# A change to a kernel

A Trainium2 kernel in raw Bass. Each change is traced through the code before it is run; then its result is given, and at the end why.

## The inputs

From the reference program:

~~~python
kernel_name = 'mk_gps_d1_gnn_r32_6f88d7'
~~~

The reference program's inputs, by name, type and shape:

~~~text
x: float32 [625, 256]
src: int32 [20625]
dst: int32 [20625]
edge_attr_64: float32 [20625, 64]
L0_gnn_Wn: float32 [3, 256, 256]
L0_gnn_bn: float32 [3, 256]
L0_gnn_We: float32 [3, 64, 256]
L0_gnn_be: float32 [3, 256]
L0_gnn_Wc: float32 [3, 512, 256]
L0_gnn_bc: float32 [3, 256]
L0_gnn_gamma: float32 [3, 256]
L0_gnn_beta: float32 [3, 256]
L0_mix_t: float32 [4]
L0_mix_w_qkv: float32 [256, 384]
L0_mix_mem_kv: float32 [2, 4, 32, 4]
L0_mix_w_out: float32 [128, 256]
L0_mix_b_out: float32 [256]
L0_mix_g_out: float32 [256]
L0_mix_g_pre: float32 [256]
L0_ffn_w1s: float32 [255, 256]
L0_ffn_b1s: float32 [255]
L0_ffn_w2s: float32 [255, 256, 256]
L0_ffn_b2s: float32 [255, 256]
~~~

## The kernel

This version passes the check below. Parts that the changes do not touch are left out, as marked.

~~~python
import numpy as np
import concourse.bass as bass
from concourse import mybir
from contextlib import ExitStack
F32 = mybir.dt.float32
BF16 = mybir.dt.bfloat16
F16 = mybir.dt.float16
I32 = mybir.dt.int32
ALU = mybir.AluOpType
ACT = mybir.ActivationFunctionType
AX = mybir.AxisListType
N = 625
D = 256
TP = 128
NT = 5
R = NT * TP
LAST = N - 4 * TP
DE = 64
EC = DE + 2
EP = 125
EB = 2 * EP
NB = 83
EG = 6
NG = -(-NB // EG)
HR = 7
ED = 3
WX = 11
JX = WX * NT
BD = 92
E_AT = 7 * 512
E_CUT = 512 - WX + 1
E_TAIL = 6 * 512 + (N - 6 * BD) * NT
NL = 3
H, DH, MEM = 4, 32, 4
HID = H * DH
LEVELS = 8
NODES = 2 ** LEVELS - 1
LEAVES = 2 ** (LEVELS - 1)
WIN = 64
NW = 10
RING = 64
PAIRS = RING // 2
EARLY = 25
NS = 16
HEAD = 8
NLHS = 5
SUM_BANKS = (0, 1, 2, 3, 5, 6)
NSEC = 4
RU = 12
EPS_LN = 1e-5
EPS_NORM = 1e-12
SORTED = range(1, LEVELS)
ORDER = (6, 3, 1, 4, 7, 2, 5)
PLACE = {l: t for t, l in enumerate(ORDER)}
FIXED = {l: [n for n in range(2 ** l) if n < HEAD or n % 2] for l in SORTED}
MOVED = {l: 2 ** l - len(FIXED[l]) for l in SORTED}
UNITS = {l: MOVED[l] + NW - 1 for l in SORTED}
BASE = {l: sum(UNITS[m] for m in ORDER[:PLACE[l]]) for l in SORTED}
BASE2 = {l: sum(len(FIXED[m]) for m in ORDER[:PLACE[l]]) for l in SORTED}
PAIR0 = {l: sum(2 ** (m - 1) for m in ORDER[:PLACE[l]]) for l in SORTED}
U = sum(UNITS.values())
U2 = sum(len(f) for f in FIXED.values())
COLS = {l: slice(BASE[l], BASE[l] + UNITS[l]) for l in SORTED}
RR = 7
PMT_AT = ((7, 66), (2, 7), (2, 8), (5, 8), (5, 12))
HALF = ((0, 512), (512, R))
B2_AT = tuple((0, k) for k in range(9, 27, 4))
B2_LAG = 4
Z2_AT = ((4, 0), (7, 0), (5, 0), (4, D), (7, D))
TOP_V = (NW - 1) * WIN * 1025
TOP_PE = (RING - 1) * 4096 + (NW - 1) * D
TOP_E = 4095 * 4097
class Chain:
    def __init__(self, eng, sem):
        self.eng, self.sem, self.n = eng, sem, 0
    def __call__(self, ins):
        ins.then_inc(self.sem, 1)
        self.n += 1
    def wait(self):
        self.eng.wait_ge(self.sem, self.n)
def rows(i):
    return TP if i < NT - 1 else LAST
def graph_layer(nc, x, src, dst, edge, Wn, bn, We, be, Wc, bc, gamma, beta, w_qkv, mem_kv, w_out, b_out, g_out,
                g_pre, w1s, b1s, w2s, b2s, out):
    ctx = ExitStack()
    with ctx:
        def sem(name):
            return ctx.enter_context(nc.semaphore(name))
        def sb(name, shape, dt=F32):
            return ctx.enter_context(nc.sbuf_tensor(name, shape, dt))
        def part(region, at, p, *dims):
            n = int(np.prod(dims))
            names = "abcd"[:len(dims)]
            flat = region[0:p, at:at + n]
            if len(dims) == 1:
                return flat
            return flat.rearrange(f"p ({' '.join(names)}) -> p {' '.join(names)}", **dict(zip(names, dims)))
        def part16(region, at, p, dt, *dims):
            n = int(np.prod(dims))
            names = "abcd"[:len(dims)]
            flat = region[0:p, at:at + n // 2].bitcast(dt)
            if len(dims) == 1:
                return flat
            return flat.rearrange(f"p ({' '.join(names)}) -> p {' '.join(names)}", **dict(zip(names, dims)))
# ... lines 105 to 109 left out
        b1_b = sb("b1_b", [128, NODES])
        w1T = sb("w1T", [128, 2, 256])
# ... lines 112 to 114 left out
        ones = sb("ones", [128, 128])
# ... lines 116 to 159 left out
        reg_q = reg[:, 25768:]
# ... lines 161 to 163 left out
        hT = part(reg_w, 3072, 128, 2, R)
# ... lines 165 to 200 left out
        AT = part(reg_q, 0, 128, NT, R)
# ... lines 202 to 206 left out
        ET = part(reg_q, 7680, 66, R)
        c_row = part(reg_q, 8320, 128, R)
        heads = part(reg_w, 5120, 128, 6, WX - 1, NT)
        xf = part(reg_q, 0, 128, NT, D)
        rb = part(reg_q, 0, 128, NT, LEAVES)
        rest = part(reg_q, 1280, 128, NT, D)
        path = part16(reg_q, 1280, 128, BF16, NT, 256)
        leafb = path[:, :, LEAVES:2 * LEAVES]
        gw = part(reg_q, 2560, 128, NT, 256)
        logit = part(reg_q, 3840, 128, NT, 256)
        side = part16(reg_q, 5120, 128, BF16, NT, 256, 2)
        onpath = part(reg_q, 5720, 128, NT, 256)
        xp = part16(reg_q, 7000, 128, BF16, 3, NT, D)
# ... lines 220 to 239 left out
        acc2 = part(reg_w, 2880, 128, NW * D // 2)
# ... lines 241 to 246 left out
        ps = ctx.enter_context(nc.psum_tensor("ps", [128, 8, 512], F32))
        ps_flat = ps[:, :, :].rearrange("p b c -> p (b c)")
        in_idx, in_x, in_vec, in_we, in_bc, in_wq, in_mkv, in_wo, in_w1s, in_late = (
            sem(n) for n in ("in_idx", "in_x", "in_vec", "in_we", "in_bc", "in_wq", "in_mkv", "in_wo", "in_w1s",
                             "in_late"))
# ... lines 252 to 255 left out
        v_chain, s_chain, g_chain = sem("v_chain"), sem("s_chain"), sem("g_chain")
        x_pad, made = sem("x_pad"), sem("made")
        MADE = {n: i + 1 for i, n in enumerate((
# ... lines 259 to 264 left out
        var_r, s_rstd, xn_ready, p_xnT, s_hT, wq_ready = (sem(n) for n in (
            "var_r", "s_rstd", "xn_ready", "p_xnT", "s_hT", "wq_ready"))
        ss_ready, s_nrm, s16_ready, p_qkv, s_qkv = (sem(n) for n in ("ss_ready", "s_nrm", "s16_ready", "p_qkv", "s_qkv"))
        p_att, v_mkv, v_km, v_sub, s_exp = (sem(n) for n in ("p_att", "v_mkv", "v_km", "v_sub", "s_exp"))
        P_ATT = {n: i + 1 for i, n in enumerate(("mkv", "kT", "kmax", "context", "sums", "qT", "values"))}
# ... lines 270 to 276 left out
        AT_V = {b: n + 1 for n, b in enumerate((0, "heads", 2, 4, 6))}
        AT_S = {b: n + 1 for n, b in enumerate((1, 3, 5))}
        l_z2, l_z2e, l_y, l_st, l_r, l_sq, l_xh, l_t, l_hT = (sem(n) for n in (
            "l_z2", "l_z2e", "l_y", "l_st", "l_r", "l_sq", "l_xh", "l_t", "l_hT"))
        g_y, x1_ready = sem("g_y"), sem("x1_ready")
        x_cut, x_rest = sem("x_cut"), sem("x_rest")
        p_lg, lg_ready, s_gw, path_ready, v_gw, p_root, s_root, g_acc = (sem(n) for n in (
            "p_lg", "lg_ready", "s_gw", "path_ready", "v_gw", "p_root", "s_root", "g_acc"))
        p_cnt, v_cnt, p_pre, v_pre, p_rk, v_rank, v_Pm, p_gwT, s_gwT, p_b2, v_b2 = (sem(n) for n in (
            "p_cnt", "v_cnt", "p_pre", "v_pre", "p_rk", "v_rank", "v_Pm", "p_gwT", "s_gwT", "p_b2", "v_b2"))
        colp_ready, tabs_u, pool_tabs, below_ready = (sem(n) for n in ("colp_ready", "tabs_u", "pool_tabs", "below_ready"))
        TABS = {n: i + 1 for i, n in enumerate(("steps", "nodes", "addresses"))}
        p_sort, s_sort, p_rows, s_rows, p_spread, spread_read, xs_ready = (sem(n) for n in (
            "p_sort", "s_sort", "p_rows", "s_rows", "p_spread", "spread_read", "xs_ready"))
        lhs_full, used, lhs2_full, used2, cleared, added = (sem(n) for n in (
            "lhs_full", "used", "lhs2_full", "used2", "cleared", "added"))
        rdiag_ready, p_rr, s_rr, g_PmT, os_ready, p_fin, fin_ready = (sem(n) for n in (
            "rdiag_ready", "p_rr", "s_rr", "g_PmT", "os_ready", "p_fin", "fin_ready"))
        def loads_of(p):
            return (in_ring[p % NS], 16 * (p // NS + 1))
        def level_of(p):
            return [l for l in ORDER if PAIR0[l] <= p][-1]
        def last_step(p):
            l = level_of(p)
            if MOVED[l] == 0:
                return BASE[l] + UNITS[l]
            return BASE[l] + max(p - PAIR0[l] + 6, HEAD + 1)
        def blocks(g):
            return range(g * EG, min((g + 1) * EG, NB))
        def registers(ap, engine, top):
            _, values = nc.values_load_multi_w_load_instructions(
                ap, engines=[engine], min_val=0, max_val=top,
                skip_runtime_bounds_check_because="tables of columns that are clamped where they are made")
            return values
        def within(value, top):
            return nc.s_assert_within(value, 0, top,
                                      skip_runtime_bounds_check_because="fields of packed tables, clamped where they are made")
        block = ctx.enter_context(nc.Block())
        def edge_group(e, g):
            to, sem_ = raw[:, g % ED, :].rearrange("p (b c) -> p b c", b=EG), in_ed[g % ED]
            n = len(blocks(g)) - (g == NG - 1)
            frm = edge[g * EG * EB:(g * EG + n) * EB, :].rearrange("(b p c) f -> p b (c f)", p=EP, c=2)
            e.dma_start(to[0:112, 0:n, :], frm[0:112]).then_inc(sem_, 16)
            e.dma_start(to[112:EP, 0:n, :], frm[112:EP]).then_inc(sem_, 16)
            if g == NG - 1:
                last = edge[(NB - 1) * EB:(NB - 1) * EB + EP, :]
                e.dma_start(to[0:63, n, 0:DE], last[0:EP:2]).then_inc(sem_, 16)
                e.dma_start(to[63:EP, n, 0:DE], last[1:EP:2]).then_inc(sem_, 16)
        def raw_loaded(g):
            return (in_ed[g % ED], 32 * (g // ED + 1) + (32 if g == NG - 1 else 0))
        def at_bank(b):
            d0, d1 = (b * BD + (WX - 1 if b else 0)), min((b + 1) * BD, N)
            o = (d0 - b * BD) * NT
            return (AT[:, :, d0:d1].rearrange("p t d -> p d t"),
                    ps[:, b, o:o + (d1 - d0) * NT].rearrange("p (d t) -> p d t", t=NT))
        @block.sync
        def _(e):
            for j, v in ((1, dst), (0, src)):
                cut = (NB - 1) * EB
                e.dma_start(idxi[0:NB - 1, j, :], v[0:cut].rearrange("(g e) -> g e", e=EB)).then_inc(in_idx, 16)
                for h in range(2):
                    e.dma_start(idxi[NB - 1:NB, j, h * EP:(h + 1) * EP], v[cut:cut + EP].unsqueeze(0)).then_inc(in_idx, 16)
            e.dma_start(we, We.rearrange("l p d -> p l d")).then_inc(in_we, 16)
            for l in range(NL):
# ... lines 341 to 346 left out
            e.dma_start(w1[:, 0, :], w1s[0:128, :]).then_inc(in_w1s, 16)
            e.dma_start(w1[0:127, 1, :], w1s[128:NODES, :]).then_inc(in_w1s, 16)
            for g in range(NL, NG):
                if g >= ED:
                    e.wait_ge(er_ready, g - ED + 1)
                edge_group(e, g)
            e.dma_start(gamma_b[:, :], gamma[NL - 1].partition_broadcast(128)).then_inc(in_late, 16)
            e.dma_start(beta_b[:, :], beta[NL - 1].partition_broadcast(128)).then_inc(in_late, 16)
            e.dma_start(b1_b[:, :], b1s.partition_broadcast(128)).then_inc(in_late, 16)
            e.dma_start(b2t[:, 0, :], b2s[0:128, :]).then_inc(in_late, 16)
            e.dma_start(b2t[0:127, 1, :], b2s[128:NODES, :]).then_inc(in_late, 16)
            e.dma_start(w_root[:, :, :], w2s[0].rearrange("(k p) d -> p k d", p=128)).then_inc(in_late, 16)
            def pair(p):
                l = level_of(p)
                n0 = 2 ** l - 1 + 2 * (p - PAIR0[l])
                e.dma_start(ring[:, p % PAIRS, :].rearrange("p (n c) -> p n c", n=2),
                            w2s[n0:n0 + 2].rearrange("n (p k) d -> p n (k d)", p=128)
                            ).then_inc(in_ring[p % NS], 16)
            e.wait_ge(edges_end, 1)
            e.wait_ge(s_w1T, 1)
            for p in range((NODES - 1) // 2):
                if p == 23:
                    e.wait_ge(l_y, NT)
                if p == EARLY:
                    e.wait_ge(v_gw, 1)
                    e.wait_ge(s_root, NT)
                if p == EARLY + 5:
                    e.wait_ge(colp_ready, 1)
# ... lines 375 to 389 left out
        def _(e):
# ... lines 391 to 401 left out
            e.memset(e65[:, 65:66], 1.0).then_inc(made, 1)
            e.memset(ones[:, :], 1.0).then_inc(made, 1)
            c(e.iota(thr[:, 0:6], [[BD, 6]], base=BD, channel_multiplier=0, allow_small_or_imprecise_dtypes=True))
            e.memset(thr[:, 6:7], float(E_CUT)).then_inc(made, 1)
            e.iota(iota[:, :], [[1, R]], base=0, channel_multiplier=0,
                   allow_small_or_imprecise_dtypes=True).then_inc(made, 1)
            c(e.memset(below[:, :], 1.0))
            c.wait()
# ... lines 410 to 443 left out
            e.tensor_scalar(row65[:, :], row0[:, :], DE + 0.5, None, ALU.is_gt).then_inc(made, 1)
            e.wait_ge(xn_ready, NT)
            e.wait_ge(wq_ready, 2)
            e.tensor_tensor(xin[:, :, :], xin[:, :, :], acc[:, :, :], ALU.add).then_inc(g_xx, 1)
# ... lines 448 to 471 left out
            e.memset(AT[:, :, N:R], 0.0).then_inc(ET_ones, 1)
            e.wait_ge(in_late, 96)
            for i in range(NT):
                e.wait_ge(l_xh, (NL - 1) * NT + i + 1)
                c(e.tensor_tensor(y[:, i, :], xhat[:, i, :], gamma_b[:, :], ALU.mult))
                c.wait()
                e.tensor_tensor(y[:, i, :], y[:, i, :], beta_b[:, :], ALU.add).then_inc(g_y, 1)
            e.wait_ge(x1_ready, NT)
            e.wait_ge(xn_ready, 2 * NT)
            for q, parts in enumerate((slice(0, NT - 1), slice(NT - 1, NT))):
                e.wait_ge(x_cut, q + 1)
                e.tensor_tensor(rest[:, parts, :], xf[:, parts, :], xp[:, 0, parts, :], ALU.subtract).then_inc(x_rest, 1)
            for q, parts in enumerate((slice(0, NT - 1), slice(NT - 1, NT))):
                e.wait_ge(x_cut, q + 3)
                e.wait_ge(x_rest, q + 1)
                e.tensor_tensor(xp[:, 2, parts, :], rest[:, parts, :], xp[:, 1, parts, :], ALU.subtract).then_inc(x_rest, 1)
            e.wait_ge(p_root, 1)
            c(e.memset(acc2, 0.0))
            for i in range(NT):
                e.wait_ge(s_root, i + 1)
                e.tensor_tensor(acc[:, i, :], acc[:, i, :], root[:, i, :], ALU.add).then_inc(g_acc, 1)
            e.wait_ge(tabs_u, TABS["addresses"])
            c.wait()
            for l in ORDER:
                n = len(FIXED[l])
# ... lines 497 to 506 left out
        def _(e):
# ... lines 508 to 518 left out
            def features(g):
                if g == 0:
                    e.wait_ge(made, MADE["er_ones"])
                e.wait_ge(*raw_loaded(g))
                n = 2 * len(blocks(g)) - (g == NG - 1)
                e.copy(er[:, 2 * g * EG:2 * g * EG + n, 0:DE],
                       raw[:, g % ED, 0:n * DE].rearrange("p (n f) -> p n f", f=DE)).then_inc(er_ready, 1)
            def wn_T(l):
                e.wait_ge(p_wnT, l + 1)
                e.copy(WnT[:, l % 2, :, :], ps[:, 5, :].rearrange("p (f k) -> p f k", f=2)).then_inc(s_wnT, 1)
            def raug(l):
                e.wait_ge(p_raug, l + 1)
                e.copy(rhs_aug[:, l, :], ps[0:66, 6, 0:D]).then_inc(s_raug, 1)
            def w12(l):
                for k in range(2):
                    e.wait_ge(p_w12, 2 * l + k + 1)
                    e.copy(W12[:, k, l, :], ps[:, 4 + 3 * k, :]).then_inc(s_w12, 1)
            def z2_first(i):
                e.wait_ge(l_z2, i + 1)
                e.copy(z2_0[:, i, :], ps[:, Z2_AT[i][0], Z2_AT[i][1]:Z2_AT[i][1] + D]).then_inc(l_z2e, 1)
# ... lines 539 to 603 left out
            def at_part(b):
                at_to, at_frm = at_bank(b)
                e.copy(at_to, at_frm).then_inc(at_ready_s, 1)
            def c_part(n):
                c0, c1 = HALF[n]
                e.wait_ge(p_c, n + 1)
                e.copy(c_row[:, c0:c1], ps[:, 7, 0:c1 - c0]).then_inc(c_ready, 1)
            e.wait_ge(at_ready, AT_V["heads"])
            at_part(1)
# ... lines 613 to 616 left out
            for l in range(NL):
                if l > 0:
                    for i in range(NT):
                        e.wait_ge(l_z2, l * NT + i + 1)
                        e.copy(z2[:, i, :], ps[:, i, 0:D]).then_inc(l_z2e, 1)
                def relu(i):
                    e.wait_ge(l_t, l * NT + i + 1)
                    for k in range(2):
                        ins = e.activation(hT[:, k, i * TP:(i + 1) * TP], ps[:, 5 + i % 3, k * TP:(k + 1) * TP], ACT.Relu,
                                           bias=vecT[:, k, 9 + l:10 + l], scale=vecT[:, k, 6 + l:7 + l])
                        if k == 0:
                            c(ins)
                        else:
                            ins.then_inc(l_hT, 1)
# ... lines 631 to 635 left out
                if l < NL - 1:
                    relu(NT - 2)
                    relu(NT - 1)
            def cut(q, n, frm):
                i0, i1 = (0, NT - 1, NT)[n:n + 2]
                e.copy(xp[:, q, i0:i1, :], frm[:, i0:i1, :]).then_inc(x_cut, 1)
            e.wait_ge(l_r, NL * NT + 1)
            e.activation(rstd[:, 0:NT - 1], rv[:, 1, 0:NT - 1], ACT.Sqrt).then_inc(l_sq, 1)
            e.wait_ge(xn_ready, 2 * NT - 1)
            cut(0, 0, xf)
            e.wait_ge(l_r, NL * NT + 2)
            e.activation(rstd[:, NT - 1:NT], rv[:, 1, NT - 1:NT], ACT.Sqrt).then_inc(l_sq, 1)
            c(e.activation(shares[:, 0:1], ones[:, 0:1], ACT.Gelu))
            for i in range(NT):
                e.wait_ge(p_xnT, NT + i + 1)
                e.copy(hT[:, :, i * TP:(i + 1) * TP],
                       ps[:, 5 + i % 2, 0:2 * TP].rearrange("p (k t) -> p k t", k=2)).then_inc(s_hT, 1)
            e.wait_ge(xn_ready, 2 * NT)
            cut(0, 1, xf)
            e.wait_ge(x_rest, 1)
            cut(1, 0, rest)
            e.wait_ge(x_rest, 2)
            cut(1, 1, rest)
            e.wait_ge(lg_ready, NT)
            c(e.activation(gw[:, :, 0:NODES], logit[:, :, 0:NODES], ACT.Abs))
            c.wait()
            e.activation(gw[:, :, 0:NODES], gw[:, :, 0:NODES], ACT.Gelu).then_inc(s_gw, 1)
            e.wait_ge(s_gw, 1)
            e.wait_ge(p_root, 1)
            for i in range(NT):
                e.activation(root[:, i, :], ps[:, 5 + i // 2, (i % 2) * D:(i % 2 + 1) * D], ACT.Copy,
                             scale=gw[:, i, 0:1]).then_inc(s_root, 1)
            def sorted_tokens(m):
                k, (c0, c1) = m // 2, HALF[m % 2]
                e.wait_ge(p_sort, m + 1)
                e.copy(xsT[:, k, c0:c1], ps[:, (0, 1, 2, 7)[m], 0:c1 - c0]).then_inc(s_sort, 1)
            for m in range(4):
                sorted_tokens(m)
            e.wait_ge(p_rows, 1)
            c(e.copy(leaf_rows[:, 0:512], ps[0:3 * LEVELS, 5, :]))
            e.copy(leaf_rows[:, 512:R], ps[0:3 * LEVELS, 6, 0:R - 512]).then_inc(s_rows, 1)
            for n, (c0, c1) in enumerate(HALF):
                e.wait_ge(p_spread, n + 1)
                e.copy(nleaf[:, c0:c1], ps[:, 3 + n, 0:c1 - c0]).then_inc(spread_read, 1)
            e.wait_ge(g_acc, NT)
            for i in range(NT):
                e.wait_ge(p_gwT, i + 1)
                c(e.copy(gwT[:, 0, i * TP:(i + 1) * TP], ps[:, (7, 2)[i % 2], 0:TP]))
                e.copy(gwT[0:127, 1, i * TP:(i + 1) * TP], ps[0:127, (7, 2)[i % 2], TP:2 * TP]).then_inc(s_gwT, 1)
            for b in range(U2):
                e.wait_ge(used2, b + 1)
# ... lines 687 to 689 left out
                c(e.copy(second[0:64, b % NSEC, :], ps[64:128, bank, 0:D // 2]))
                e.copy(second[64:128, b % NSEC, :], ps[64:128, bank, D // 2:D]).then_inc(cleared, 1)
                if b == BASE2[RR] + 12:
                    e.wait_ge(p_rr, 1)
                    e.copy(rank_row[:, 0:4 * TP], ps[:, 7, :]).then_inc(s_rr, 1)
                if b == BASE2[RR] + 17:
                    e.wait_ge(p_rr, 2)
                    e.copy(rank_row[:, 4 * TP:], ps[:, 7, 0:TP]).then_inc(s_rr, 1)
        @block.vector
        def _(e):
# ... lines 700 to 881 left out
            def at_part(b):
                at_to, at_frm = at_bank(b)
                e.tensor_copy(at_to, at_frm).then_inc(at_ready, 1)
# ... lines 885 to 896 left out
            def times_share(l, i):
                if l > 0:
                    e.wait_ge(l_hT, (l - 1) * NT + i + 1)
                tile = slice(i * TP, (i + 1) * TP)
                e.tensor_tensor(hTc[:, :, tile], hT[:, :, tile], c_row[:, tile].unsqueeze(1).broadcast_to([128, 2, TP]),
                                ALU.mult).then_inc(hc_ready, 1)
# ... lines 903 to 911 left out
            def layer_tile(l, i):
# ... lines 913 to 924 left out
                e.tensor_scalar(xhat[:, i, :], ps[:, i, 0:D], mv[:, i, 0:1], rstd[:, i:i + 1], ALU.subtract,
                                ALU.mult).then_inc(l_xh, 1)
            for l in range(NL - 1):
                for i in range(NT):
# ... lines 929 to 933 left out
            def tile_end(i):
                e.wait_ge(g_y, i + 1)
                e.scalar_tensor_tensor(out=acc[:, i, :], in0=y[:, i, :], scalar=0.0, in1=acc[:, i, :], op0=ALU.max,
                                       op1=ALU.add).then_inc(x1_ready, 1)
                e.wait_ge(x1_ready, i + 1)
                c(e.bn_stats(stats[:, i, :], acc[:, i, :]))
            def norm_end(i0, i1):
                c.wait()
                for i in range(i0, i1):
                    c(e.bn_aggr(mv[:, i, :], stats[:, i, :]))
                c.wait()
                c(e.tensor_scalar(rv[:, 0, i0:i1], mv[:, i0:i1, 1], EPS_LN, None, ALU.add))
                c.wait()
                e.reciprocal(rv[:, 1, i0:i1], rv[:, 0, i0:i1]).then_inc(l_r, 1)
                e.wait_ge(l_sq, NL * NT + (1 if i0 == 0 else 2))
                for i in range(i0, i1):
                    e.tensor_scalar(xf[:, i, :], acc[:, i, :], mv[:, i, 0:1], rstd[:, i:i + 1], ALU.subtract,
                                    ALU.mult).then_inc(xn_ready, 1)
            for i in range(NT):
                layer_tile(NL - 1, i)
                if i >= 1:
                    tile_end(i - 1)
            norm_end(0, NT - 1)
            tile_end(NT - 1)
            norm_end(NT - 1, NT)
            e.wait_ge(in_late, 96)
            for i in range(NT):
                e.wait_ge(p_lg, i + 1)
                e.tensor_tensor(logit[:, i, 0:NODES], ps[:, i % 2, 0:NODES], b1_b[:, :], ALU.add).then_inc(lg_ready, 1)
                e.wait_ge(lg_ready, i + 1)
                c(e.tensor_scalar(side[:, i, 0:NODES, 0], logit[:, i, 0:NODES], 0.0, None, ALU.is_le))
                c(e.tensor_scalar(side[:, i, 0:NODES, 1], logit[:, i, 0:NODES], 0.0, None, ALU.is_gt))
            e.wait_ge(x_rest, 4)
            c(e.memset(path[:, :, 1:2], 1.0))
            c.wait()
            for l in range(LEVELS - 1):
                n = 2 ** l
                ins = e.tensor_tensor(path[:, :, 2 * n:4 * n].rearrange("p t (k two) -> p t k two", two=2),
# ... lines 972 to 976 left out
                else:
                    ins.then_inc(path_ready, 1)
            e.wait_ge(path_ready, 1)
            c(e.tensor_tensor(rb, leafb, iota[:, 0:LEAVES].unsqueeze(1).broadcast_to([128, NT, LEAVES]), ALU.mult))
            e.wait_ge(p_cnt, 1)
# ... lines 982 to 988 left out
            c.wait()
            e.tensor_reduce(out=rank[:, :], in_=rb, axis=AX.X, op=ALU.add).then_inc(v_rank, 1)
            e.wait_ge(v_rank, 1)
            for i in range(NT):
                e.tensor_scalar(Pm[:, i, :], iota[:, :], rank[:, i:i + 1], None, ALU.is_equal).then_inc(v_Pm, 1)
            e.wait_ge(p_pre, 1)
            c(e.tensor_scalar(Gw, ps[0:NW - 1, 2, 128:128 + LEAVES], bound[0:NW - 1, :], None, ALU.is_lt))
            e.tensor_scalar(pre_i, ps[0:1, 2, 128:128 + LEAVES], float(R - 1), None, ALU.min).then_inc(v_pre, 1)
            e.wait_ge(s_gw, 1)
            e.tensor_tensor(onpath[:, :, 0:NODES], gw[:, :, 0:NODES], path[:, :, 1:NODES + 1], ALU.mult).then_inc(v_gw, 1)
            e.wait_ge(v_gw, 1)
            for l in range(1, LEVELS):
                c(e.tensor_reduce(out=cols[:, :, l], in_=onpath[:, :, 2 ** l - 1:2 ** (l + 1) - 1], axis=AX.X, op=ALU.add))
            c.wait()
# ... lines 1003 to 1055 left out
            def level_rows(t, n):
                c0, c1 = HALF[n]
                if n == 0:
                    if t > 1:
                        e.wait_ge(lhs_full, BASE[ORDER[t - 1]])
                        e.wait_ge(lhs2_full, BASE2[ORDER[t - 1]])
                    c(e.tensor_scalar(nrow[:, t % 2 * R:(t % 2 + 1) * R], nleaf, LEVELS - 1 - ORDER[t], None,
                                      ALU.logical_shift_right))
                e.wait_ge(p_spread, 2 * t + n + 3)
                e.tensor_tensor(xs[t % 2][:, :, c0:c1], xsT[:, :, c0:c1],
                                ps[:, 5 + n if t == 0 else 7, 0:c1 - c0].unsqueeze(1).broadcast_to([128, 2, c1 - c0]),
                                ALU.mult).then_inc(spread_read, 1)
            def masked(to, t, off, node):
                nodes = nrow[:, t % 2 * R:(t % 2 + 1) * R]
                return e.scalar_tensor_tensor(out=to, in0=nodes[:, bass.ds(off, WIN)].unsqueeze(1).broadcast_to([128, 2, WIN]),
                                              scalar=node, in1=xs[t % 2][:, :, bass.ds(off, WIN)], op0=ALU.is_equal,
                                              op1=ALU.mult)
            level_rows(0, 0)
            level_rows(0, 1)
            for t, l in enumerate(ORDER):
                e.wait_ge(spread_read, 2 * t + 4)
                c.wait()
                for k in range(UNITS[l]):
# ... lines 1079 to 1092 left out
                        level_rows(t + 1, 0)
                    if k == 6 and t < len(ORDER) - 1:
                        level_rows(t + 1, 1)
                    if (t, k - B2_LAG) in B2_AT:
                        i = B2_AT.index((t, k - B2_LAG))
                        e.wait_ge(p_b2, i + 1)
                        e.wait_ge(g_acc, i + 1)
                        e.tensor_tensor(acc[:, i, :], ps[:, 7, 0:D], acc[:, i, :], ALU.add).then_inc(v_b2, 1)
                    if k == 8 and l == RR:
# ... lines 1102 to 1104 left out
                    if (l, k) in PMT_AT:
                        w = PMT_AT.index((l, k))
                        e.wait_ge(s_rr, 2)
                        e.wait_ge(made, MADE["rowid"])
                        e.wait_ge(used, last_step(PAIRS * 3 + 3))
# ... lines 1110 to 1125 left out
        def _(e):
            def mm(to, lhsT, rhs, start, stop):
                return e.matmul(to, lhsT, rhs, start=start, stop=stop, skip_group_check=True)
            def tr(to, frm, k):
                return e.transpose(to, frm, ident[0:k, 0:k])
# ... lines 1131 to 1140 left out
            def wn_T(l):
                e.wait_ge(in_w[l], 32)
                if l > 0:
                    e.wait_ge(s_wnT, l)
                for f in range(2):
                    for k in range(2):
                        ins = tr(ps[:, 5, f * 256 + k * 128:f * 256 + (k + 1) * 128], wn[:, k, l, f * 128:(f + 1) * 128], 128)
                ins.then_inc(p_wnT, 1)
# ... lines 1149 to 1161 left out
            def w12(l):
                e.wait_ge(s_wnT, l + 1)
                for k in range(2):
                    if l == 0:
                        e.wait_ge(s_we, 1)
                    else:
                        e.wait_ge(s_w12, 2 * l + k - 1)
                    for half in range(2):
                        for f in range(2):
                            ins = mm(ps[:, 4 + 3 * k, half * D:(half + 1) * D], WnT[:, l % 2, f, k * 128:(k + 1) * 128],
                                     wc[:, 2 * half + f, l, :], f == 0, f == 1)
                    ins.then_inc(p_w12, 1)
# ... lines 1174 to 1242 left out
            def z2_first(i):
                b, o = Z2_AT[i]
                if i >= 3:
                    e.wait_ge(l_z2e, i - 2)
                for k in range(2):
                    ins = mm(ps[:, b, o:o + D], hT[:, k, i * TP:(i + 1) * TP], W12[:, k, 0, D:2 * D], k == 0, k == 1)
                ins.then_inc(l_z2, 1)
# ... lines 1250 to 1295 left out
            def h_w2(l, tiles):
                for i in tiles:
                    e.wait_ge(l_hT, (l - 1) * NT + i + 1)
                    for k in range(2):
                        ins = mm(ps[:, i, 0:D], hT[:, k, i * TP:(i + 1) * TP], W12[:, k, l, D:2 * D], k == 0, k == 1)
                    ins.then_inc(l_z2, 1)
            def own(l, i):
                e.wait_ge(hc_ready, l * NT + i + 1)
                for k in range(2):
                    mm(ps[:, i, 0:D], hTc[:, k, i * TP:(i + 1) * TP], W12[:, k, l, 0:D], l > 0 and k == 0, False)
                return mm(ps[:, i, 0:D], ET[:, i * TP:(i + 1) * TP], rhs_aug[:, l, :], False, l == 0)
            def around(l, i):
                for j in range(NT):
                    ins = mm(ps[:, i, 0:D], AT[:, j, i * TP:(i + 1) * TP], (z2 if l else z2_0)[:, j, :], l == 0 and j == 0,
                             l > 0 and j == NT - 1)
                return ins
            def back(l, i):
                e.wait_ge(l_xh, l * NT + i + 1)
                if i >= 3:
                    e.wait_ge(l_hT, l * NT + i - 2)
                for k in range(2):
                    ins = tr(ps[:, 5 + i % 3, k * TP:(k + 1) * TP], xhat[:, i, k * 128:(k + 1) * 128], 128)
                ins.then_inc(l_t, 1)
            def share_row(n):
                c0, c1 = HALF[n]
                return mm(ps[:, 7, 0:c1 - c0], row65[DE:EC, 0:1].broadcast_to([2, 128]), ET[DE:EC, c0:c1], True, True)
# ... lines 1322 to 1352 left out
                    back(l, NT - 2)
                    h_w2(l + 1, range(3))
                    back(l, NT - 1)
            for i in range(NT):
                e.wait_ge(xn_ready, NT + i + 1)
                if i >= 2:
                    e.wait_ge(s_hT, NT + i - 1)
                for k in range(2):
                    ins = tr(ps[:, 5 + i % 2, k * TP:(k + 1) * TP], xf[:, i, k * 128:(k + 1) * 128], 128)
                ins.then_inc(p_xnT, 1)
            for i in range(NT):
                e.wait_ge(s_hT, NT + i + 1)
                if i >= 2:
                    e.wait_ge(lg_ready, i - 1)
                for k in range(2):
                    ins = mm(ps[:, i % 2, 0:NODES], hT[:, k, i * TP:(i + 1) * TP], w1T[:, k, 0:NODES], k == 0, k == 1)
                ins.then_inc(p_lg, 1)
            e.wait_ge(in_late, 96)
            for i in range(NT):
                for k in range(2):
                    ins = mm(ps[:, 5 + i // 2, (i % 2) * D:(i % 2 + 1) * D], hT[:, k, i * TP:(i + 1) * TP], w_root[:, k, :],
                             k == 0, k == 1)
            ins.then_inc(p_root, 1)
            e.wait_ge(made, MADE["zeros_b"])
            mm(ps[:, 3, :], zeros_b[:, 0:128], zeros_b[:, :], True, True)
            mm(ps[:, 4, 0:LEAVES], zeros_b[:, 0:128], zeros_b[:, 0:LEAVES], True, True)
            e.wait_ge(path_ready, 1)
            for i in range(NT):
                ins = mm(ps[:, 2, 0:1], leafb[:, i, :], ones_b[:, 0:1], i == 0, i == NT - 1)
            ins.then_inc(p_cnt, 1)
# ... lines 1383 to 1390 left out
            mm(ps[:, 3, :].rearrange("p (t n) -> p t n", t=4), counts, below_f.unsqueeze(1).broadcast_to([128, 4, LEAVES]),
               False, True)
            mm(ps[:, 4, 0:LEAVES], counts, below_f, False, True).then_inc(p_rk, 1)
            mm(ps[0:NW - 1, 2, 128:128 + LEAVES], count[:, 0:1].broadcast_to([128, NW - 1]), below_f, True, True
               ).then_inc(p_pre, 1)
            def sort_tokens(k):
                for i in range(NT):
                    e.wait_ge(v_Pm, i + 1)
                    for q in range(3):
                        for n, (c0, c1) in enumerate(HALF):
                            ins = mm(ps[:, (0, 1, 2, 7)[2 * k + n], 0:c1 - c0], xp[:, q, i, k::2], Pm[:, i, c0:c1],
                                     q == 0 and i == 0, q == 2 and i == NT - 1)
                ins.then_inc(p_sort, 2)
            e.wait_ge(x_rest, 4)
            sort_tokens(0)
            e.wait_ge(v_pre, 1)
            e.wait_ge(s_root, NT)
            sort_tokens(1)
            e.wait_ge(colp_ready, 1)
            for n, (c0, c1) in enumerate(HALF):
                for i in range(NT):
                    ins = mm(ps[0:3 * LEVELS, 5 + n, 0:c1 - c0], colp[:, i, :, :].rearrange("p q r -> p (q r)"),
                             Pm[:, i, c0:c1], i == 0, i == NT - 1)
            ins.then_inc(p_rows, 1)
            def spread(t, n):
                c0, c1 = HALF[n]
                if t > 0:
                    e.wait_ge(spread_read, 2 * t + n + 2)
                if t == 1:
                    e.wait_ge(s_gwT, NT)
                if t == 2:
                    e.wait_ge(v_b2, NT)
                mm(ps[:, (5 if t == 0 else 3) + n if t < 1 else 7, 0:c1 - c0], sel[:, ORDER[t] if t >= 0 else 0, :],
                   leaf_rows[:, c0:c1], True, True).then_inc(p_spread, 1)
            e.wait_ge(s_rows, 1)
            e.wait_ge(pool_tabs, 1)
            e.wait_ge(v_rank, 1)
            for t in (-1, 0):
                for n in range(2):
                    spread(t, n)
            e.wait_ge(tabs_u, TABS["steps"])
            mm(ps[:, 6, 128:128 + 2 * U], ones_b[0:NW - 1, :], cmp.rearrange("p f u -> p (f u)"), True, True
               ).then_inc(p_pre, 1)
            e.wait_ge(s_sort, 4)
            e.wait_ge(v_gw, 1)
            for i in range(NT):
                if i >= 2:
                    e.wait_ge(s_gwT, i - 1)
                tr(ps[:, (7, 2)[i % 2], 0:TP], onpath[:, i, 0:128], 128)
                tr(ps[0:127, (7, 2)[i % 2], TP:2 * TP], onpath[:, i, 128:NODES], 128).then_inc(p_gwT, 1)
            e.wait_ge(spread_read, 2)
            e.wait_ge(s_gwT, 4)
            for b in range(5):
                mm(ps[:, b, :], zeros_b[:, 0:128], zeros_b[:, :], True, True)
            e.wait_ge(tabs_u, TABS["addresses"])
            for t, l in enumerate(ORDER):
                for k in range(UNITS[l]):
                    u = BASE[l] + k
                    if u % RU == 0:
                        at = registers(tab_pe[0:1, u:min(u + RU, U)], mybir.EngineType.PE, TOP_PE)
                    if k == 1 and t == PLACE[RR] + 1:
                        e.wait_ge(s_rr, 2)
                    if (t, k) in B2_AT:
                        i = B2_AT.index((t, k))
                        e.wait_ge(spread_read, 6)
                        e.wait_ge(s_gwT, NT)
                        if i:
                            e.wait_ge(v_b2, i)
                        mm(ps[:, 7, 0:D], gwT[:, 0, i * TP:(i + 1) * TP], b2t[:, 0, :], True, False)
                        mm(ps[:, 7, 0:D], gwT[0:127, 1, i * TP:(i + 1) * TP], b2t[0:127, 1, :], False, True).then_inc(p_b2, 1)
                    if k == 1 and t < len(ORDER) - 1:
                        spread(t + 1, 0)
# ... lines 1463 to 1468 left out
                    if second:
# ... lines 1470 to 1473 left out
                        if b in (4, 5):
                            e.wait_ge(spread_read, b - 1)
                    e.wait_ge(lhs_full, u + 1)
                    at_w = within(at[u % RU] & 4095, (NW - 1) * D)
# ... lines 1478 to 1488 left out
                    if l == RR and k in (9, 14):
                        n = (9, 14).index(k)
                        e.wait_ge((rdiag_ready, s_rr)[n], 1)
                        mm(ps[:, 7, 0:(4 * TP, TP)[n]], ones[:, :],
                           rdiag[:, 4 * n:4 + n, :].rearrange("p t n -> p (t n)"), True, True).then_inc(p_rr, 1)
            e.wait_ge(s_rr, 2)
            e.wait_ge(g_PmT, NT)
            def unsort(i, w):
                ins = mm(ps[:, (5, 6, 7, 0, 1)[i], 0:D], PmT[:, w, i * TP:(i + 1) * TP], os_[:, w, :], w == 0, w == NT - 1)
                if w == NT - 1:
                    ins.then_inc(p_fin, 1)
# ... lines 1500 to 1505 left out
_INS = ["x", "src", "dst", "edge_attr_64", "L0_gnn_Wn", "L0_gnn_bn", "L0_gnn_We", "L0_gnn_be", "L0_gnn_Wc", "L0_gnn_bc",
        "L0_gnn_gamma", "L0_gnn_beta", "L0_mix_w_qkv", "L0_mix_mem_kv", "L0_mix_w_out", "L0_mix_b_out",
        "L0_mix_g_out", "L0_mix_g_pre", "L0_ffn_w1s", "L0_ffn_b1s", "L0_ffn_w2s", "L0_ffn_b2s"]
def kernel(**inputs):
# ... lines 1510 to 1515 left out
    for name in _INS:
        a = _np.ascontiguousarray(inputs[name])
        arrays[f"in_{name}_dram"] = a
        args.append(nc.dram_tensor(f"in_{name}_dram", a.shape, _mybir.dt.from_np(a.dtype), kind="ExternalInput").ap())
    out = nc.dram_tensor("out_0_dram", (N, D), F32, kind="ExternalOutput").ap()
# ... lines 1521 to 1524 left out
~~~

## The check

Each version is built for the chip and then run in the instruction-level simulator with its race detector on. The run must end, and the outputs must be finite and agree with the reference within bounds. A version can fail by a data race, a semaphore race, a deadlock, NaN or inf, wrong values, a read of memory that it has not written, or a refusal by the build. The simulator fills memory that was never written with NaN and refuses most reads of bytes that still belong to an earlier tile. The race detector takes semaphore waits and drains, with what follows from them, as order. Queue order serves between TensorE's matmuls and transposes, except in the row-tile case below; on another engine it does not order a compute instruction's write after an earlier compute instruction's read, whatever the distance. It also counts as data races, when nothing orders them, two engines on one PSUM bank and 32-partition quadrant, reads included; two matmuls from different row tiles of one tiling mode into one bank and quadrant; and two Pool instructions in which different Q7 cores both read or both write the same 16 partitions, the cores being counted from each operand's start partition. A wait on an engine's compute instruction covers its earlier compute instructions. Most reads of SBUF or PSUM bytes last written under another tensor's name are refused, padding included.

## Change 1, to the kernel above

~~~diff
--- before.py
+++ after.py
@@ -64,7 +64,7 @@
 RR = 7
 PMT_AT = ((7, 66), (2, 7), (2, 8), (5, 8), (5, 12))
 HALF = ((0, 512), (512, R))
-B2_AT = tuple((0, k) for k in range(9, 27, 4))
+B2_AT = tuple((7, k) for k in range(24, 53, 6))
 B2_LAG = 4
 Z2_AT = ((4, 0), (7, 0), (5, 0), (4, D), (7, D))
 TOP_V = (NW - 1) * WIN * 1025
@@ -210,10 +210,9 @@
         xf = part(reg_q, 0, 128, NT, D)
         rb = part(reg_q, 0, 128, NT, LEAVES)
         rest = part(reg_q, 1280, 128, NT, D)
-        path = part16(reg_q, 1280, 128, BF16, NT, 256)
+        path = part16(reg_q, 3840, 128, BF16, NT, 256)
         leafb = path[:, :, LEAVES:2 * LEAVES]
         gw = part(reg_q, 2560, 128, NT, 256)
-        logit = part(reg_q, 3840, 128, NT, 256)
         side = part16(reg_q, 5120, 128, BF16, NT, 256, 2)
         onpath = part(reg_q, 5720, 128, NT, 256)
         xp = part16(reg_q, 7000, 128, BF16, 3, NT, D)
@@ -280,8 +279,8 @@
             "l_z2", "l_z2e", "l_y", "l_st", "l_r", "l_sq", "l_xh", "l_t", "l_hT"))
         g_y, x1_ready = sem("g_y"), sem("x1_ready")
         x_cut, x_rest = sem("x_cut"), sem("x_rest")
-        p_lg, lg_ready, s_gw, path_ready, v_gw, p_root, s_root, g_acc = (sem(n) for n in (
-            "p_lg", "lg_ready", "s_gw", "path_ready", "v_gw", "p_root", "s_root", "g_acc"))
+        p_lg, s_gw, path_ready, g_gw, p_root, s_root, g_acc = (sem(n) for n in (
+            "p_lg", "s_gw", "path_ready", "g_gw", "p_root", "s_root", "g_acc"))
         p_cnt, v_cnt, p_pre, v_pre, p_rk, v_rank, v_Pm, p_gwT, s_gwT, p_b2, v_b2 = (sem(n) for n in (
             "p_cnt", "v_cnt", "p_pre", "v_pre", "p_rk", "v_rank", "v_Pm", "p_gwT", "s_gwT", "p_b2", "v_b2"))
         colp_ready, tabs_u, pool_tabs, below_ready = (sem(n) for n in ("colp_ready", "tabs_u", "pool_tabs", "below_ready"))
@@ -368,7 +367,9 @@
                 if p == 23:
                     e.wait_ge(l_y, NT)
                 if p == EARLY:
-                    e.wait_ge(v_gw, 1)
+                    e.wait_ge(v_rank, 1)
+                    e.wait_ge(x_rest, 4)
+                    e.wait_ge(g_gw, 1)
                     e.wait_ge(s_root, NT)
                 if p == EARLY + 5:
                     e.wait_ge(colp_ready, 1)
@@ -481,15 +482,17 @@
             for q, parts in enumerate((slice(0, NT - 1), slice(NT - 1, NT))):
                 e.wait_ge(x_cut, q + 1)
                 e.tensor_tensor(rest[:, parts, :], xf[:, parts, :], xp[:, 0, parts, :], ALU.subtract).then_inc(x_rest, 1)
+            e.wait_ge(path_ready, 1)
+            e.wait_ge(s_gw, 1)
+            e.tensor_tensor(onpath[:, :, 0:NODES], gw[:, :, 0:NODES], path[:, :, 1:NODES + 1], ALU.mult).then_inc(g_gw, 1)
             for q, parts in enumerate((slice(0, NT - 1), slice(NT - 1, NT))):
                 e.wait_ge(x_cut, q + 3)
                 e.wait_ge(x_rest, q + 1)
                 e.tensor_tensor(xp[:, 2, parts, :], rest[:, parts, :], xp[:, 1, parts, :], ALU.subtract).then_inc(x_rest, 1)
-            e.wait_ge(p_root, 1)
-            c(e.memset(acc2, 0.0))
             for i in range(NT):
                 e.wait_ge(s_root, i + 1)
                 e.tensor_tensor(acc[:, i, :], acc[:, i, :], root[:, i, :], ALU.add).then_inc(g_acc, 1)
+            c(e.memset(acc2, 0.0))
             e.wait_ge(tabs_u, TABS["addresses"])
             c.wait()
             for l in ORDER:
@@ -641,25 +644,27 @@
                 e.copy(xp[:, q, i0:i1, :], frm[:, i0:i1, :]).then_inc(x_cut, 1)
             e.wait_ge(l_r, NL * NT + 1)
             e.activation(rstd[:, 0:NT - 1], rv[:, 1, 0:NT - 1], ACT.Sqrt).then_inc(l_sq, 1)
-            e.wait_ge(xn_ready, 2 * NT - 1)
-            cut(0, 0, xf)
+            def x_T(i):
+                e.wait_ge(p_xnT, NT + i + 1)
+                e.copy(hT[:, :, i * TP:(i + 1) * TP],
+                       ps[:, 5 + i % 2, 0:2 * TP].rearrange("p (k t) -> p k t", k=2)).then_inc(s_hT, 1)
+            for i in range(NT - 1):
+                x_T(i)
             e.wait_ge(l_r, NL * NT + 2)
             e.activation(rstd[:, NT - 1:NT], rv[:, 1, NT - 1:NT], ACT.Sqrt).then_inc(l_sq, 1)
             c(e.activation(shares[:, 0:1], ones[:, 0:1], ACT.Gelu))
-            for i in range(NT):
-                e.wait_ge(p_xnT, NT + i + 1)
-                e.copy(hT[:, :, i * TP:(i + 1) * TP],
-                       ps[:, 5 + i % 2, 0:2 * TP].rearrange("p (k t) -> p k t", k=2)).then_inc(s_hT, 1)
+            x_T(NT - 1)
             e.wait_ge(xn_ready, 2 * NT)
+            cut(0, 0, xf)
             cut(0, 1, xf)
+            e.wait_ge(p_lg, NT)
+            c(e.activation(gw[:, :, 0:NODES], ps[:, 0:NT, 0:NODES], ACT.Abs))
+            c.wait()
+            e.activation(gw[:, :, 0:NODES], gw[:, :, 0:NODES], ACT.Gelu).then_inc(s_gw, 1)
             e.wait_ge(x_rest, 1)
             cut(1, 0, rest)
             e.wait_ge(x_rest, 2)
             cut(1, 1, rest)
-            e.wait_ge(lg_ready, NT)
-            c(e.activation(gw[:, :, 0:NODES], logit[:, :, 0:NODES], ACT.Abs))
-            c.wait()
-            e.activation(gw[:, :, 0:NODES], gw[:, :, 0:NODES], ACT.Gelu).then_inc(s_gw, 1)
             e.wait_ge(s_gw, 1)
             e.wait_ge(p_root, 1)
             for i in range(NT):
@@ -669,11 +674,13 @@
                 k, (c0, c1) = m // 2, HALF[m % 2]
                 e.wait_ge(p_sort, m + 1)
                 e.copy(xsT[:, k, c0:c1], ps[:, (0, 1, 2, 7)[m], 0:c1 - c0]).then_inc(s_sort, 1)
-            for m in range(4):
-                sorted_tokens(m)
+            sorted_tokens(0)
+            sorted_tokens(1)
             e.wait_ge(p_rows, 1)
             c(e.copy(leaf_rows[:, 0:512], ps[0:3 * LEVELS, 5, :]))
             e.copy(leaf_rows[:, 512:R], ps[0:3 * LEVELS, 6, 0:R - 512]).then_inc(s_rows, 1)
+            sorted_tokens(2)
+            sorted_tokens(3)
             for n, (c0, c1) in enumerate(HALF):
                 e.wait_ge(p_spread, n + 1)
                 e.copy(nleaf[:, c0:c1], ps[:, 3 + n, 0:c1 - c0]).then_inc(spread_read, 1)
@@ -956,14 +963,10 @@
             norm_end(0, NT - 1)
             tile_end(NT - 1)
             norm_end(NT - 1, NT)
-            e.wait_ge(in_late, 96)
-            for i in range(NT):
-                e.wait_ge(p_lg, i + 1)
-                e.tensor_tensor(logit[:, i, 0:NODES], ps[:, i % 2, 0:NODES], b1_b[:, :], ALU.add).then_inc(lg_ready, 1)
-                e.wait_ge(lg_ready, i + 1)
-                c(e.tensor_scalar(side[:, i, 0:NODES, 0], logit[:, i, 0:NODES], 0.0, None, ALU.is_le))
-                c(e.tensor_scalar(side[:, i, 0:NODES, 1], logit[:, i, 0:NODES], 0.0, None, ALU.is_gt))
-            e.wait_ge(x_rest, 4)
+            for tiles in (slice(0, NT - 1), slice(NT - 1, NT)):
+                e.wait_ge(p_lg, tiles.stop)
+                c(e.tensor_scalar(side[:, tiles, 0:NODES, 0], ps[:, tiles, 0:NODES], 0.0, None, ALU.is_le))
+                c(e.tensor_scalar(side[:, tiles, 0:NODES, 1], ps[:, tiles, 0:NODES], 0.0, None, ALU.is_gt))
             c(e.memset(path[:, :, 1:2], 1.0))
             c.wait()
             for l in range(LEVELS - 1):
@@ -994,9 +997,7 @@
             e.wait_ge(p_pre, 1)
             c(e.tensor_scalar(Gw, ps[0:NW - 1, 2, 128:128 + LEAVES], bound[0:NW - 1, :], None, ALU.is_lt))
             e.tensor_scalar(pre_i, ps[0:1, 2, 128:128 + LEAVES], float(R - 1), None, ALU.min).then_inc(v_pre, 1)
-            e.wait_ge(s_gw, 1)
-            e.tensor_tensor(onpath[:, :, 0:NODES], gw[:, :, 0:NODES], path[:, :, 1:NODES + 1], ALU.mult).then_inc(v_gw, 1)
-            e.wait_ge(v_gw, 1)
+            e.wait_ge(g_gw, 1)
             for l in range(1, LEVELS):
                 c(e.tensor_reduce(out=cols[:, :, l], in_=onpath[:, :, 2 ** l - 1:2 ** (l + 1) - 1], axis=AX.X, op=ALU.add))
             c.wait()
@@ -1093,8 +1094,8 @@
                         level_rows(t + 1, 0)
                     if k == 6 and t < len(ORDER) - 1:
                         level_rows(t + 1, 1)
-                    if (t, k - B2_LAG) in B2_AT:
-                        i = B2_AT.index((t, k - B2_LAG))
+                    if (l, k - B2_LAG) in B2_AT:
+                        i = B2_AT.index((l, k - B2_LAG))
                         e.wait_ge(p_b2, i + 1)
                         e.wait_ge(g_acc, i + 1)
                         e.tensor_tensor(acc[:, i, :], ps[:, 7, 0:D], acc[:, i, :], ALU.add).then_inc(v_b2, 1)
@@ -1353,30 +1354,40 @@
                     back(l, NT - 2)
                     h_w2(l + 1, range(3))
                     back(l, NT - 1)
-            for i in range(NT):
+            e.wait_ge(in_late, 96)
+            e.wait_ge(l_xh, NL * NT)
+            for i in range(NT):
+                mm(ps[:, i, 0:NODES], ones[0:1, :], b1_b[0:1, :], True, False)
+            def x_T(i):
                 e.wait_ge(xn_ready, NT + i + 1)
                 if i >= 2:
                     e.wait_ge(s_hT, NT + i - 1)
                 for k in range(2):
                     ins = tr(ps[:, 5 + i % 2, k * TP:(k + 1) * TP], xf[:, i, k * 128:(k + 1) * 128], 128)
                 ins.then_inc(p_xnT, 1)
-            for i in range(NT):
+            def logits(i):
                 e.wait_ge(s_hT, NT + i + 1)
-                if i >= 2:
-                    e.wait_ge(lg_ready, i - 1)
                 for k in range(2):
-                    ins = mm(ps[:, i % 2, 0:NODES], hT[:, k, i * TP:(i + 1) * TP], w1T[:, k, 0:NODES], k == 0, k == 1)
+                    ins = mm(ps[:, i, 0:NODES], hT[:, k, i * TP:(i + 1) * TP], w1T[:, k, 0:NODES], False, k == 1)
                 ins.then_inc(p_lg, 1)
-            e.wait_ge(in_late, 96)
+            x_T(0)
+            x_T(1)
+            for i in range(NT - 2):
+                logits(i)
+                x_T(i + 2)
+            logits(NT - 2)
+            logits(NT - 1)
+            e.wait_ge(s_hT, 2 * NT)
             for i in range(NT):
                 for k in range(2):
                     ins = mm(ps[:, 5 + i // 2, (i % 2) * D:(i % 2 + 1) * D], hT[:, k, i * TP:(i + 1) * TP], w_root[:, k, :],
                              k == 0, k == 1)
             ins.then_inc(p_root, 1)
             e.wait_ge(made, MADE["zeros_b"])
+            e.wait_ge(s_gw, 1)
+            e.wait_ge(path_ready, 1)
             mm(ps[:, 3, :], zeros_b[:, 0:128], zeros_b[:, :], True, True)
             mm(ps[:, 4, 0:LEAVES], zeros_b[:, 0:128], zeros_b[:, 0:LEAVES], True, True)
-            e.wait_ge(path_ready, 1)
             for i in range(NT):
                 ins = mm(ps[:, 2, 0:1], leafb[:, i, :], ones_b[:, 0:1], i == 0, i == NT - 1)
             ins.then_inc(p_cnt, 1)
@@ -1405,20 +1416,20 @@
             sort_tokens(0)
             e.wait_ge(v_pre, 1)
             e.wait_ge(s_root, NT)
-            sort_tokens(1)
             e.wait_ge(colp_ready, 1)
-            for n, (c0, c1) in enumerate(HALF):
-                for i in range(NT):
+            for i in range(NT):
+                for n, (c0, c1) in enumerate(HALF):
                     ins = mm(ps[0:3 * LEVELS, 5 + n, 0:c1 - c0], colp[:, i, :, :].rearrange("p q r -> p (q r)"),
                              Pm[:, i, c0:c1], i == 0, i == NT - 1)
             ins.then_inc(p_rows, 1)
+            sort_tokens(1)
             def spread(t, n):
                 c0, c1 = HALF[n]
                 if t > 0:
                     e.wait_ge(spread_read, 2 * t + n + 2)
                 if t == 1:
                     e.wait_ge(s_gwT, NT)
-                if t == 2:
+                if t == PLACE[B2_AT[0][0]] + 2:
                     e.wait_ge(v_b2, NT)
                 mm(ps[:, (5 if t == 0 else 3) + n if t < 1 else 7, 0:c1 - c0], sel[:, ORDER[t] if t >= 0 else 0, :],
                    leaf_rows[:, c0:c1], True, True).then_inc(p_spread, 1)
@@ -1432,7 +1443,7 @@
             mm(ps[:, 6, 128:128 + 2 * U], ones_b[0:NW - 1, :], cmp.rearrange("p f u -> p (f u)"), True, True
                ).then_inc(p_pre, 1)
             e.wait_ge(s_sort, 4)
-            e.wait_ge(v_gw, 1)
+            e.wait_ge(g_gw, 1)
             for i in range(NT):
                 if i >= 2:
                     e.wait_ge(s_gwT, i - 1)
@@ -1450,9 +1461,10 @@
                         at = registers(tab_pe[0:1, u:min(u + RU, U)], mybir.EngineType.PE, TOP_PE)
                     if k == 1 and t == PLACE[RR] + 1:
                         e.wait_ge(s_rr, 2)
-                    if (t, k) in B2_AT:
-                        i = B2_AT.index((t, k))
-                        e.wait_ge(spread_read, 6)
+                    if (l, k) in B2_AT:
+                        i = B2_AT.index((l, k))
+                        e.wait_ge(spread_read, 2 * t + 6)
+                        e.wait_ge(s_rr, 2)
                         e.wait_ge(s_gwT, NT)
                         if i:
                             e.wait_ge(v_b2, i)
~~~

### Trace

1. Hunks in order.
- `B2_AT` goes from (0, 9..25) to (7, 24, 30, 36, 42, 48); the first field becomes a level.
- `path` moves to `reg_q` word 3840; `logit` is removed.
- `lg_ready` and `v_gw` go; `g_gw` comes.
- Sync `EARLY` waits on `v_rank`, `x_rest`, `g_gw`, `s_root`.
- Pool takes over the `onpath` product and moves the `acc2` memset later.
- ACT does `x_T` copies earlier, then `cut(0, ...)`, then Abs straight from `ps[:, 0:NT, 0:NODES]` (banks 0 to 4), and reorders `sorted_tokens` around `p_rows`.
- VE drops the bias add and computes `side` straight from `ps[:, tiles, 0:NODES]`.
- VE waits on `g_gw` instead of making `onpath`, and its b2 add is keyed by level.
- PE puts the bias in by a K=1 matmul, interleaves transposes and logits over banks 0 to 4, adds waits, swaps `sort_tokens(1)` with the rows, and keys b2 by level.

2. `B2_AT`. For l = 7, `FIXED[7]` has 8 + 60 = 68 nodes, so `MOVED[7]` = 60 and `UNITS[7]` = 69. `range(24, 53, 6)` gives 24, 30, 36, 42, 48: five tiles. The VE trips are at 28 to 52, below 69, so all five run. `PLACE[7]` = 4, and PE's `e.wait_ge(spread_read, 2 * t + 6)` asks for 14. The increments are 2 from `nleaf` and 2 for each of six `level_rows` (t = 0 to 5), so 14 exists, with t = 5 issued at VE trip k = 6 or before. Can it hang on `s_rr` 2? ACT makes that at b = `BASE2[RR]` + 17; the lines that increment `used2` are left out. The k = 9 and 14 matmuls precede k = 24 on PE, so no printed line forms a cycle.

3. Bank 7 after b2. `spread(6, 0)` is issued at t = 5, k = 1, with `if t == PLACE[B2_AT[0][0]] + 2` giving 6 and `e.wait_ge(v_b2, NT)`. Thus the next write of bank 7 waits for VE's five adds. Between adds, `e.wait_ge(v_b2, i)` holds the PE write.

4. `path` space. It holds 5·256 bf16 = 640 words: 3840 to 4480. `gw` is 2560 to 3840, `side` starts at 5120. No overlap with `rest` (1280 to 2560) any more, so dropping `e.wait_ge(x_rest, 4)` on VE frees nothing that `path` writes. `rb` at words 0 to 640 overlays `xf` tiles 0 to 2. Does anything hold VE's `rb` write after the last reads of `xf`? The readers are PE transposes, ACT `cut(0, ...)` and the Pool subtraction into `rest`. VE waits `p_cnt` 1 only after writing `rb`; before it VE has waited `p_lg` 5.

5. Following that: `c(e.tensor_tensor(rb, leafb, ...))` comes after `e.wait_ge(path_ready, 1)`, VE's own semaphore, and `p_lg` 5. `p_lg` 5 follows `s_hT` 2·NT, that is, ACT's `x_T(4)`, which precedes `cut(0, 0)` and `cut(0, 1)` in ACT's queue. Both cuts read `xf`, as do Pool's two subtractions that follow `x_cut`. The old `x_rest` 4 wait covered all of these: 2 increments from the `rest` subtractions and 2 from the second pass. It is removed from VE, and the printed lines place no other wait on `x_cut` or `x_rest` between `norm_end(NT - 1, NT)` and `rb`. So VE writes words 0 to 640 while ACT's copy of `xf[:, 0:4, :]`, or Pool's `xf` read, may be unfinished. That is an unordered write against a read in SBUF. The lines left out inside the path loop (972 to 976) could matter only if they held a wait on Pool or ACT; not guessed at.

6. VE and ACT on the logits. After `logits(4)`, PE's `p_lg` reaches NT = 5. ACT: `e.wait_ge(p_lg, NT)`, then `c(e.activation(gw[:, :, 0:NODES], ps[:, 0:NT, 0:NODES], ACT.Abs))`, reading banks 0 to 4 on all quadrants. VE, first trip: `tiles.stop` = 4, so `e.wait_ge(p_lg, 4)`, two `tensor_scalar` on banks 0 to 3; second trip: `e.wait_ge(p_lg, 5)`, two on bank 4. Does anything order ACT's read and VE's reads?

7. ACT's wait list before Abs: `p_xnT`, `l_r`, `xn_ready` 2·NT, `p_lg` 5. The VE semaphores among them are incremented in `norm_end`, before VE's `side` instructions. `p_lg` is PE's, and PE's `logits` waits only on `s_hT`. So nothing makes ACT wait for `side`. The other way, VE's waits are on `p_lg` alone; ACT's Abs increments only the chain semaphore, and `s_gw` comes from the Gelu, which VE does not wait on here. In the old code ACT read `logit` in SBUF after `lg_ready`, and VE alone read the bank. In the second VE trip both engines are released on bank 4 by the same count.

8. The Trainium skill's page "PSUM — Partial Sum Buffer" states that two engines on one bank and quadrant at once collide, ScalarE read with VectorE read included. The check counts the same pair, reads included. The pair is unordered on every schedule.

9. PE's bias matmul. `mm(ps[:, i, 0:NODES], ones[0:1, :], b1_b[0:1, :], True, False)` is fp32, K = 1, 255 columns in one bank; `in_late` 96 covers `b1_b`. `l_xh` at 15 covers VE's last reads of banks 0 to 4. `logits` then accumulates with start False onto bits set by the bias matmul in every quadrant, since M = 128. The K = 1 and K = 128 tiles are not two row tiles of one mode. Values come out as logit plus bias.

10. PE's writes during VE's first `side` trip go to bank 4 (`logits(4)`) and to 5 to 7, while VE reads 0 to 3: disjoint. Before zeroing banks 3 and 4, PE waits `s_gw` and `path_ready`, which cover both readers.

11. Pool. `onpath` (5720 to 7000) overlays the tail of `side` (to 6400); Pool waits `path_ready`, VE's last path product, which covers the `side` reads. `s_gw` covers `gw`. The `x_rest` 1 and 2 that ACT needs for `cut(1, ...)` are issued by Pool before it waits on `s_gw`, and ACT makes `s_gw` before those cuts, so no cycle. `acc2` (`reg_w` 2880 to 4160) overlays `hT`, but its memset is behind `s_root` 5, behind `p_root`, behind the last `hT` read.

12. PE order with `sort_tokens(1)` after the rows: `p_sort` grows by 2 each; ACT takes sorts 0 and 1, then `p_rows`, then 2 and 3, the same order. Banks 5 and 6 are free after `s_root` 5, bank 2 after `v_pre`.

13. Weighing. The banks are shared by ACT's Abs and VE's `side` reads with no semaphore between them, certain on every schedule; VE's `rb` write over `xf` is a second unordered pair by the printed lines, met later. Numbers, space and progress raise nothing. The forecast is a data race, first as a PSUM bank conflict on banks 0 to 4.

Verdict before the run: it fails with a data race (chance of passing: 4 in 100).

### Result

The version failed with a data race.

~~~text
PsumBankConflict: PSUM bank conflict (core 0): Activation READ(ps) and the earlier DVE READ(ps) both use PSUM bank 0, partitions 0-31, and nothing orders them: the earlier instruction is DVE instruction #244 and engine Activation is only synchronized with DVE instructions through #242.
Prior Instruction I-4278 : DVE TensorScalarPtr out=[dt.bfloat16@reg_set+61777:[[75136, 128], [512, 4], [2, 255]]] in=[dt.float32@ps_set:[[4096, 128], [512, 4], [1, 255]], 0] op0=AluOpType.is_gt reverse0=False op1=AluOpType.bypass reverse1=False apply_transpose=False is_tensor_scalar_addr=False is_scalar_tensor_tensor=False is_tensor_tensor_scan=False negate_second_output=False  update:S[v_chain]++1
Current Instruction I-3108 : ACT Activation wait:S[p_lg]>=5 out=[dt.float32@reg_set+28328:[[37568, 128], [256, 5], [1, 255]]] in=[dt.float32@ps_set:[[4096, 128], [512, 5], [1, 255]], 0, 1, 0] func=ActivationFunctionType.Abs  update:S[s_chain]++1
~~~

## Trying a fix

Steps 6 to 8 found it: ACT's Abs I-3108, released by `p_lg` 5, meets DVE #244, `is_gt` of VE's four-tile trip, on bank 0, partitions 0-31; ACT is ordered only through #242. Step 5's unordered `rb` write over `xf` needs a wait too.

~~~diff
--- before.py
+++ after.py
@@ -280,6 +280,6 @@
         g_y, x1_ready = sem("g_y"), sem("x1_ready")
         x_cut, x_rest = sem("x_cut"), sem("x_rest")
-        p_lg, s_gw, path_ready, g_gw, p_root, s_root, g_acc = (sem(n) for n in (
-            "p_lg", "s_gw", "path_ready", "g_gw", "p_root", "s_root", "g_acc"))
+        p_lg, side_ready, s_gw, path_ready, g_gw, p_root, s_root, g_acc = (sem(n) for n in (
+            "p_lg", "side_ready", "s_gw", "path_ready", "g_gw", "p_root", "s_root", "g_acc"))
         p_cnt, v_cnt, p_pre, v_pre, p_rk, v_rank, v_Pm, p_gwT, s_gwT, p_b2, v_b2 = (sem(n) for n in (
             "p_cnt", "v_cnt", "p_pre", "v_pre", "p_rk", "v_rank", "v_Pm", "p_gwT", "s_gwT", "p_b2", "v_b2"))
@@ -659,4 +659,5 @@
             cut(0, 1, xf)
             e.wait_ge(p_lg, NT)
+            e.wait_ge(side_ready, 2)
             c(e.activation(gw[:, :, 0:NODES], ps[:, 0:NT, 0:NODES], ACT.Abs))
             c.wait()
@@ -967,5 +968,6 @@
                 e.wait_ge(p_lg, tiles.stop)
                 c(e.tensor_scalar(side[:, tiles, 0:NODES, 0], ps[:, tiles, 0:NODES], 0.0, None, ALU.is_le))
-                c(e.tensor_scalar(side[:, tiles, 0:NODES, 1], ps[:, tiles, 0:NODES], 0.0, None, ALU.is_gt))
+                e.tensor_scalar(side[:, tiles, 0:NODES, 1], ps[:, tiles, 0:NODES], 0.0, None,
+                                ALU.is_gt).then_inc(side_ready, 1)
             c(e.memset(path[:, :, 1:2], 1.0))
             c.wait()
@@ -981,4 +983,5 @@
                     ins.then_inc(path_ready, 1)
             e.wait_ge(path_ready, 1)
+            e.wait_ge(x_rest, 2)
             c(e.tensor_tensor(rb, leafb, iota[:, 0:LEAVES].unsqueeze(1).broadcast_to([128, NT, LEAVES]), ALU.mult))
             e.wait_ge(p_cnt, 1)
~~~

`side_ready` 2 follows all four VE reads, and VE needs only `p_lg` 5, which ACT's earlier `x_T(4)` feeds, so no cycle. `x_rest` 2 covers both Pool reads of `xf` and, through `x_cut`, both cuts. The later chain wait on the `path` memset covers `is_gt`. Semaphores return to the old number. The risk is the removed `x_rest` 4 wait, which may have guarded buffers declared in left-out lines, and b2's late place. A pass is more likely than not. Chance of passing: 77 in 100.

The patched version passed the check.

The run confirms that the race detector finds nothing unordered in the patched version on the paths that it executed; it was not run on a chip. The patch cures the bank fault: Abs starts after all four VE reads, giving up their overlap. ACT's kept `e.wait_ge(p_lg, NT)` is redundant, since `side_ready` 2 implies it. `x_rest` 2 holds `rb` until the cuts and both Pool reads of `xf` end; no run tested that hunk alone, so its need rests on the code.

## Why change 1 failed

The deciding rule is the check's own: two engines on one PSUM bank and 32-partition quadrant, reads included, need an order. The skill page on PSUM has the same pair. The older kernel was safe because VE alone read the logit banks.

For `rb` the rule is that a write needs an order after other engines' earlier reads of the same words; `e.wait_ge(x_rest, 4)` had supplied it.

On a chip, harm comes whenever the PSUM reads overlap: the page measured ScalarE-read with VectorE-read raising `PSUM_COLLISION`, with mostly wrong data for the readers. How often they would overlap here is not run.

The trace in hindsight. The trace's forecast was right, by the right cause: steps 6 to 8 decided it, and they hold. The message's bank 0 is one of the banks 0 to 4 that it named.

Step 5's second fault is not in the message, and lines 972 to 976 stay unseen. The patched version puts a wait in front of `rb`, so its pass neither shows nor refutes that fault.

Step 2 rested partly on left-out `used2` lines. The patched version keeps `B2_AT` and passes, which settles that doubt about a hang for the simulator.

To carry over. When a change lets a second engine read a PSUM bank directly instead of an SBUF copy, check that two readers of the same bank and 32-partition quadrant are ordered with each other; one producer semaphore awaited by both orders each after the producer, but not the two readers with each other.
